# A change to a kernel

A Trainium2 kernel in raw Bass. Each change is traced through the code before it is run; then its result is given, and at the end why.

## The inputs

From the reference program:

~~~python
kernel_name = 'mk_gnn_preln_d4_gnn_r32_7aa908'
~~~

The reference program's inputs, by name, type and shape:

~~~text
x: float32 [1024, 128]
src: int32 [16384]
dst: int32 [16384]
edge_weight: float32 [16384]
L0_gnn_Wm1: float32 [256, 256]
L0_gnn_bm1: float32 [256]
L0_gnn_Wm2: float32 [256, 256]
L0_gnn_bm2: float32 [256]
L0_gnn_Wn1: float32 [512, 512]
L0_gnn_bn1: float32 [512]
L0_gnn_Wn2: float32 [512, 128]
L0_gnn_bn2: float32 [128]
L1_gnn_W0: float32 [128, 128]
L1_gnn_a_src0: float32 [4, 32]
L1_gnn_a_dst0: float32 [4, 32]
L1_gnn_b0: float32 [128]
L1_gnn_W1: float32 [128, 128]
L1_gnn_a_src1: float32 [4, 32]
L1_gnn_a_dst1: float32 [4, 32]
L1_gnn_b1: float32 [128]
L1_gnn_W2: float32 [128, 128]
L1_gnn_a_src2: float32 [4, 32]
L1_gnn_a_dst2: float32 [4, 32]
L1_gnn_b2: float32 [128]
L1_gnn_ln0_g: float32 [128]
L1_gnn_ln0_b: float32 [128]
L1_gnn_ln1_g: float32 [128]
L1_gnn_ln1_b: float32 [128]
L2_gnn_W: float32 [128, 128]
L2_gnn_b: float32 [128]
L3_gnn_W1: float32 [128, 128]
L3_gnn_b1: float32 [128]
L3_gnn_W2: float32 [128, 128]
L3_gnn_b2: float32 [128]
~~~

## The kernel

This version passes the check below. Parts that the changes do not touch are left out, as marked.

~~~python
from contextlib import ExitStack
import concourse.bass as bass
from concourse import mybir
from concourse.alu_op_type import AluOpType as ALU
P = 128
N, E, D = 1024, 16384, 128
NB = N // P
T = E // P
F2 = 2 * D
PAIR = 2 * P
NPAIR = E // PAIR + NB
NCH = 2 * NPAIR
NASK = NPAIR + 2
HEADS, C = 4, 32
CAP = 10
LN_EPS = 1e-5
SLOPE = 0.2
FRAC = 1.0 / 1024.0
FAR = -1e30
BANK = 512
fp32, bf16, fp16 = mybir.dt.float32, mybir.dt.bfloat16, mybir.dt.float16
i32, u32, i16 = mybir.dt.int32, mybir.dt.uint32, mybir.dt.int16
# ... lines 23 to 26 left out
        self.eng, self.sem, self.count, self.base = eng, sem, 0, 0
# ... lines 28 to 31 left out
def gnn_kernel(nc, I, out):
    ctx = ExitStack()
    with ctx:
        sems = {}
        def S(name):
            if name not in sems:
                sems[name] = ctx.enter_context(nc.semaphore(name))
            return sems[name]
        def sb(name, shape, dt=fp32):
            return ctx.enter_context(nc.sbuf_tensor(name, shape, dt))
        PS = ctx.enter_context(nc.psum_tensor("PS", [P, 8 * BANK], fp32))
        def bank(k, n=1):
# ... lines 44 to 50 stand in the diff
        notbefb = sb("notbefb", [P, P], bf16)
        ones = sb("ones", [P, P])
        onesb = sb("onesb", [P, P], bf16)
        x = sb("x", [P, NB, D])
        srci = sb("srci", [P, T], i32)
# ... lines 56 to 63 stand in the diff
        bm2r = sb("bm2r", [1, F2])
        h = sb("h", [P, NB, D + 1])
        hn = sb("hn", [P, NB, D])
        hnT = sb("hnT", [P, N])
        ssq = sb("ssq", [P, NB])
        nrm = sb("nrm", [P, NB])
        Ur = sb("Ur", [P, NB, D + 1])
        hT = sb("hT", [P, N])
        bst = sb("bst", [P, NB, 6])
        bmv = sb("bmv", [P, NB, 2])
        ve = sb("ve", [P, NB])
        sd = sb("sd", [P, NB])
        rstd = sb("rstd", [P, NB])
        rt = sb("rt", [P, NB])
        BT = sb("BT", [P, NB, N])
        bflat = BT[:].rearrange("p b n -> p (b n)")
        PQ = bflat[:, NB * N // 2:NB * N].rearrange("p (b t f) -> p b t f", b=NB, t=2)
# ... lines 81 to 89 stand in the diff
        pb = sb("pb", [P, NB])
        off = sb("off", [P, NB])
        pos = sb("pos", [P, T])
        posi = sb("posi", [P, T], i32)
        loi = sb("loi", [P, T], i32)
# ... lines 95 to 103 stand in the diff
        sew0 = sb("sew0", [P, NCH])
        sewv = sb("sewv", [P, NCH])
        sewb = sb("sewb", [P, NCH], bf16)
        ssrc = sb("ssrc", [P, NCH], i32)
# ... lines 108 to 110 left out
        srcl = sb("srcl", [P, NCH])
        dstf = sb("dstf", [P, NCH])
        valid = sb("valid", [P, NCH])
        rngp = sb("rngp", [P, 2, NCH])
        rngm = sb("rngm", [P, 2, NCH])
        rngf = sb("rngf", [P, 2, NPAIR])
        rngi = sb("rngi", [P, NPAIR], i32)
# ... lines 118 to 148 stand in the diff
        Acols = sb("Acols", [P, 3, 2 * HEADS])
# ... lines 150 to 176 stand in the diff
        b31 = sb("b31", [P, 1])
        b32 = sb("b32", [P, D])
        HP = msum[:].rearrange("p i n -> p (i n)").bitcast(bf16)[:, 0:3 * NB * (D + 1)]\
# ... lines 180 to 182 left out
        zT = TT[0]
        block = ctx.enter_context(nc.Block())
        @block.sync
        def _(eng):
            eng.dma_start(x[:], I["x"].rearrange("(b p) f -> p b f", p=P)).then_inc(S("x_loaded"), 16)
            eng.dma_start(srci[:], I["src"].rearrange("(p t) -> p t", t=T)).then_inc(S("edges_loaded"), 16)
            eng.dma_start(dsti[:], I["dst"].rearrange("(p t) -> p t", t=T)).then_inc(S("edges_loaded"), 16)
            eng.dma_start(ew, I["edge_weight"].rearrange("(p t) -> p t", t=T)).then_inc(S("edges_loaded"), 16)
            eng.dma_start(Wm1[:], I["L0_gnn_Wm1"].rearrange("(k p) n -> p k n", p=P)).then_inc(S("wm_loaded"), 16)
            eng.dma_start(Wm2[:], I["L0_gnn_Wm2"].rearrange("(k p) n -> p k n", p=P)).then_inc(S("wm_loaded"), 16)
            eng.dma_start(bm1[:], I["L0_gnn_bm1"].partition_broadcast(P)).then_inc(S("wm_loaded"), 16)
            eng.dma_start(bm2[:], I["L0_gnn_bm2"].rearrange("(a n) -> a n", a=1)).then_inc(S("wm_loaded"), 16)
            for l in range(3):
                eng.dma_start(Wg[:, l, :], I[f"L1_gnn_W{l}"]).then_inc(S("wg_loaded"), 16)
                for i, a in enumerate(("src", "dst")):
                    eng.dma_start(acol[:, l, i:i + 1], I[f"L1_gnn_a_{a}{l}"].rearrange("h (c o) -> (h c) o", o=1))\
# ... lines 199 to 206 stand in the diff
            eng.dma_start(Qtab.rearrange("(b p) f -> p b f", p=P), PQ[:, :, 1, :]).then_inc(S("tables_stored"), 16)
            eng.wait_ge(S("tables_stored"), 32)
            eng.dma_start(Wn2[:], I["L0_gnn_Wn2"].rearrange("(k p) n -> p k n", p=P)).then_inc(S("wn_loaded"), 16)
            for k in range(4):
                eng.dma_start(bn1[:, k:k + 1], I["L0_gnn_bn1"][k * P:(k + 1) * P].rearrange("(p o) -> p o", o=1))\
                   .then_inc(S("wn_loaded"), 16)
            eng.dma_start(bn2[:], I["L0_gnn_bn2"].partition_broadcast(P)).then_inc(S("wn_loaded"), 16)
            eng.dma_start(b2[:], I["L2_gnn_b"].partition_broadcast(P)).then_inc(S("w3_loaded"), 16)
            eng.dma_start(W3[:, 0, :], I["L3_gnn_W1"]).then_inc(S("w3_loaded"), 16)
            eng.dma_start(W3[:, 1, :], I["L3_gnn_W2"]).then_inc(S("w3_loaded"), 16)
            eng.dma_start(b31[:], I["L3_gnn_b1"].rearrange("(p o) -> p o", o=1)).then_inc(S("w3_loaded"), 16)
            eng.dma_start(b32[:], I["L3_gnn_b2"].partition_broadcast(P)).then_inc(S("w3_loaded"), 16)
            eng.wait_ge(S("gathers_over"), 1)
            eng.wait_ge(S("kept_out"), NB)
            eng.dma_start(Wn1, I["L0_gnn_Wn1"].rearrange("(k p) n -> p k n", p=P)).then_inc(S("wn_loaded"), 16)
# ... lines 222 to 225 left out
        def _(eng):
# ... lines 227 to 255 left out
            g.partition_all_reduce(rngm[:].rearrange("p a c -> p (a c)"), rngp[:].rearrange("p a c -> p (a c)"),
                                   P, bass.bass_isa.ReduceOp.max).then_inc(S("spans_reduced"), 1)
# ... lines 258 to 265 left out
                eng.wait_ge(S("slot0_landed"), 64 * i + 64)
                g.sem_inc(S("gathered"), 1)
            eng.wait_ge(S("slot1_landed"), 64 * rounds)
# ... lines 269 to 274 stand in the diff
            def layernorm(k):
                eng.wait_ge(S(f"{k}_var"), 1)
                a.activation(sd[:], ve[:], ACT.Sqrt).then_inc(S(f"{k}_sd"), 1)
            layernorm("ln0")
# ... lines 279 to 284 left out
            a.activation(hT[:], bank(0, 2), ACT.Copy).then_inc(S("ln0_hT"), 1)
# ... lines 286 to 290 left out
            for b in range(NB):
                a.activation(hn[:, b, :], h[:, b, 0:D], ACT.Copy, scale=nrm[:, b:b + 1]).then_inc(S("hn_ready"), 1)
            eng.wait_ge(S("hn_Tp"), 1)
            a.activation(hnT[:], bank(0, 2), ACT.Copy).then_inc(S("hnT_ready"), 1)
            for b in range(NB):
                eng.wait_ge(S("sim_done"), b + 1)
                a.activation(Esim[:, b, :], bank(2 + b % 2), ACT.Exp).then_inc(S("esim_ready"), 1)
            for b in range(NB):
                eng.wait_ge(S("u_done"), b + 1)
                a.activation(Ur[:, b, :], bank(b % 2)[:, 0:D + 1], ACT.Copy).then_inc(S("u_ready"), 1)
            eng.wait_ge(S("WgT_done"), 1)
            a.activation(WgT[:].rearrange("p l f -> p (l f)"), bank(4), ACT.Copy).then_inc(S("WgT_ready"), 1)
            a.activation(Wx[:, :, 0:D], Wg[:, 0:3, :], ACT.Copy).then_inc(S("Wx_ready"), 1)
# ... lines 304 to 309 left out
            a.activation(m1T[:].rearrange("p k e -> p (k e)"), bank(6), ACT.Relu).then_inc(S("m1_ready"), 1)
            def scaled_onehots(g):
# ... lines 312 to 315 left out
                a.activation(OHs32[:], OHs[:], ACT.Copy).then_inc(S("scaled_ready"), 1)
            with eng.Fori(0, NB) as b:
                g0 = eng.value_load(tabs[0:1, bass.ds(b, 1)], min_val=0, max_val=NPAIR - 2)
                end = eng.value_load(tabs[0:1, bass.ds(b + NB, 1)], min_val=1, max_val=NPAIR - 1)
                with eng.Fori(g0, end) as g:
# ... lines 321 to 324 left out
                    a.activation(m2s[:].rearrange("p k e -> p (k e)"), bank(7), ACT.Relu).then_inc(S("m2_ready"), 1)
                    eng.wait_ge(S("t_done"), g + 2)
                    a.activation(m1T[:].rearrange("p k e -> p (k e)"), bank(6), ACT.Relu).then_inc(S("m1_ready"), 1)
# ... lines 328 to 330 left out
                a.activation(msum[:, :, bass.ds(b * P, P)], bank(4)[:, 0:F2].rearrange("p (f n) -> p f n", f=2),
                             ACT.Copy)\
                    .then_inc(S("msum_out"), 1)
            for b in range(NB):
                eng.wait_ge(S("SKT_done"), b + 1)
                a.activation(SKT[:, :, b * P:(b + 1) * P],
                             bank(6 + b % 2).bitcast(bf16).rearrange("p (j n) -> p j n", j=NB), ACT.Copy,
                             scale=1.0 / FRAC).then_inc(S("SKT_ready"), 1)
# ... lines 339 to 344 stand in the diff
                a.activation(n1T[:, m, half * BANK:(half + 1) * BANK], bank(6 + i % 2), ACT.Relu, bias=bn1[:, m:m + 1])\
                    .then_inc(S("n1_ready"), 1)
# ... lines 347 to 385 stand in the diff
            transposed("ln5")
            eng.wait_ge(S("w3_loaded"), 80)
            for half in range(2):
                eng.wait_ge(S("z_done"), half + 1)
                a.activation(zT[:, half * BANK:(half + 1) * BANK], bank(6 + half), ACT.Relu, bias=b31[:])\
                    .then_inc(S("z_ready"), 1)
        @block.vector
        def _(eng):
            v = nc.vector
            link = Chain(eng, S("vector_chain"))
            def link_all(send):
                for b in range(NB):
                    last = send(b)
                link(last)
            def layernorm(k, src, dst, relu=True):
                link_all(lambda b: v.bn_stats(bst[:, b, :], src[:, b, :]))
                link_all(lambda b: v.bn_aggr(bmv[:, b, :], bst[:, b, :]))
                v.tensor_scalar(ve[:], bmv[:, :, 1], LN_EPS, None, ALU.add).then_inc(S(f"{k}_var"), 1)
                eng.wait_ge(S(f"{k}_sd"), 1)
                link(v.reciprocal(rstd[:], sd[:]))
                link(v.tensor_tensor(rt[:], rstd[:], rstd[:], ALU.mult))
                link(v.tensor_tensor(rt[:], rt[:], ve[:], ALU.mult))
                link(v.tensor_scalar(rt[:], rt[:], -0.5, 1.5, ALU.mult, ALU.add))
                link(v.tensor_tensor(rstd[:], rstd[:], rt[:], ALU.mult))
                link_all(lambda b: v.tensor_scalar(dst[:, b, 0:D], src[:, b, :], bmv[:, b, 0:1], rstd[:, b:b + 1],
# ... lines 411 to 416 stand in the diff
            link(v.memset(bm2p[:], 0.0))
            link(v.memset(h[:, :, D:D + 1], 1.0))
            eng.wait_ge(S("x_loaded"), 16)
            layernorm("ln0", x, h)
# ... lines 421 to 423 left out
            link_all(lambda b: v.tensor_scalar(H[:, b, :], blkf[:], float(b), None, ALU.is_equal))
# ... lines 425 to 434 left out
            v.tensor_copy(identb[:], ident[:]).then_inc(S("consts"), 1)
# ... lines 436 to 449 left out
            v.reciprocal(nrm[:], nrm[:]).then_inc(S("norms_inverted"), 1)
            eng.wait_ge(S("wg_loaded"), 16 * 17)
# ... lines 452 to 483 left out
            for t in range(T):
                u = t % RING
                if t >= RING:
                    eng.wait_ge(S("sort_free"), t - RING + 1)
# ... lines 488 to 491 left out
            eng.wait_ge(S("sort_free"), T)
# ... lines 493 to 495 left out
            v.tensor_scalar(sdst, paired(skey), N - 1, None, ALU.bitwise_and).then_inc(S("indices_ready"), 1)
            v.tensor_scalar(gsrc, paired(ssrc), 0, None, ALU.max).then_inc(S("indices_ready"), 1)
            v.tensor_copy(sewv[:], bank(5)[:, NCH:2 * NCH]).then_inc(S("sort_read"), 1)
# ... lines 499 to 505 left out
            v.tensor_tensor(rngp[:, 0, :], sew0[:], valid[:], ALU.mult).then_inc(S("spans_masked"), 1)
# ... lines 507 to 523 left out
            v.tensor_tensor(MS[:], G[:, 0, 0, :, :], G[:, 0, 1, :, :], ALU.add).then_inc(S("msg_ready"), 1)
# ... lines 525 to 550 left out
            v.tensor_tensor(MS[:], G[:, 1, 0, :, :], G[:, 1, 1, :, :], ALU.add).then_inc(S("msg_ready"), 1)
            with eng.Fori(0, NB) as b:
                g0 = eng.value_load(tabs[0:1, bass.ds(b, 1)], min_val=0, max_val=NPAIR - 2)
                end = eng.value_load(tabs[0:1, bass.ds(b + NB, 1)], min_val=1, max_val=NPAIR - 1)
                with eng.Fori(g0, end) as g:
# ... lines 556 to 571 left out
                    for k in range(2):
                        last = v.tensor_scalar(OHs[:, k, :], iotaN[:, 0:P], srcl[:, bass.ds(2 * g + 2 + k, 1)], None,
                                               ALU.is_equal)
                    last.then_inc(S("src_onehots"), 1)
                    eng.wait_ge(S("counts_added"), g + 2)
# ... lines 577 to 588 stand in the diff
            link(v.tensor_scalar(rden[:], rden[:], -1.0, None, ALU.mult))
            eng.wait_ge(S("SKT_done"), 1)
# ... lines 591 to 596 stand in the diff
            every = lambda ap: ap.unsqueeze(1).to_broadcast([P, NB, D])
            nodes = lambda k: bank(k, 2).rearrange("p (b f) -> p b f", f=D)
# ... lines 599 to 667 stand in the diff
                link(v.tensor_copy(HP[:, k, :, :], h[:] if k == 0 else Ur[:]))
                if k < 2:
                    link(v.tensor_tensor(Ur[:], h[:] if k == 0 else Ur[:], HP[:, k, :, :], ALU.subtract))
            v.tensor_copy(rank[:], rden[:, 0:2]).then_inc(S("HP_ready"), 1)
            eng.wait_ge(S("mean_done"), 1)
            link_all(lambda b: v.tensor_copy(cnt[:, b:b + 1],
                                             bank(4 + b // 3)[:, b % 3 * EXT + D:b % 3 * EXT + D + 1]))
            link(v.tensor_scalar(none[:], cnt[:], 1.0, -1.0, ALU.min, ALU.mult))
# ... lines 676 to 691 left out
            v.tensor_tensor(hT[:], hT[:], bank(4, 2), ALU.add).then_inc(S("wsum_ready"), 1)
# ... lines 693 to 696 left out
        def _(eng):
            t = nc.tensor
            def transpose_nodes(src, banks):
                for b in range(NB):
                    last = t.transpose(PS[:, banks * BANK + b * P:banks * BANK + (b + 1) * P], src[:, b, 0:D], ident[:])
                return last
# ... lines 703 to 705 left out
            t.matmul(bank(6)[:, NB:2 * NB], ones[:], tot[:], start=True, stop=True).then_inc(S("prefixed"), 1)
# ... lines 707 to 710 left out
            for b in range(NB):
                if b >= 2:
                    eng.wait_ge(S("PQ_ready"), b - 1)
                to = bank(2 + b % 2)
                t.matmul(to[:, 0:F2], hT[:, b * P:(b + 1) * P], Wm1[:, 0, :], start=True, stop=True)
                t.matmul(to[:, F2:2 * F2], hT[:, b * P:(b + 1) * P], Wm1[:, 1, :], start=True, stop=False)
                t.matmul(to[:, F2:2 * F2], ones[0:1, :], bm1[0:1, :], start=False, stop=True).then_inc(S("PQ_done"), 1)
# ... lines 718 to 723 left out
            def matched(b):
# ... lines 725 to 727 left out
                for i, m in enumerate(others):
                    col = b % (NB // 2) * P
# ... lines 730 to 732 left out
            for i in range(T):
                eng.wait_ge(S("sort_onehots"), i + 1)
                t.matmul(bank(5)[:, 0:2 * NCH], OHlo[:, i % RING, :], KV[:, i % RING, :, :].rearrange("p k c -> p (k c)"),
                         start=(i == 0), stop=(i == T - 1)).then_inc(S("sort_free"), 1)
# ... lines 737 to 748 left out
                if i == 96:
                    eng.wait_ge(S("wg_loaded"), 16 * 17)
# ... lines 751 to 772 left out
            def second_layer(k):
                to = bank(7)[:, k * F2:(k + 1) * F2]
# ... lines 775 to 789 left out
            with eng.Fori(0, NB) as b:
# ... lines 791 to 825 left out
                eng.wait_ge(S("counts_out"), b + 1)
# ... lines 827 to 843 left out
            for i in range(8):
                m, half = divmod(i, 2)
                if i >= 2:
                    eng.wait_ge(S("n1_ready"), i - 1)
                for c in range(4):
                    src = hT[:] if c == 0 else catT[c - 1]
                    last = t.matmul(bank(6 + i % 2), Wn1[:, c, m * P:(m + 1) * P], src[:, half * BANK:(half + 1) * BANK],
# ... lines 851 to 853 left out
            for b in range(NB):
                for m in range(4):
# ... lines 856 to 933 stand in the diff
                    for k in range(3):
                        w = D + 1 if k == 0 else D
                        last = t.matmul(bank(4 + b // 3)[:, b % 3 * EXT:b % 3 * EXT + w],
# ... lines 937 to 940 left out
            transpose_nodes(Y, 0).then_inc(S("agg_Tp"), 1)
# ... lines 942 to 982 left out
~~~

## The check

Each version is built for the chip and then run in the instruction-level simulator with its race detector on. The run must end, and the outputs must be finite and agree with the reference within bounds. A version can fail by a data race, a semaphore race, a deadlock, NaN or inf, wrong values, a read of memory that it has not written, or a refusal by the build. The simulator fills memory that was never written with NaN and refuses most reads of bytes that still belong to an earlier tile. The race detector takes semaphore waits and drains, with what follows from them, as order. Queue order serves between TensorE's matmuls and transposes, except in the row-tile case below; on another engine it does not order a compute instruction's write after an earlier compute instruction's read, whatever the distance. It also counts as data races, when nothing orders them, two engines on one PSUM bank and 32-partition quadrant, reads included; two matmuls from different row tiles of one tiling mode into one bank and quadrant; and two Pool instructions in which different Q7 cores both read or both write the same 16 partitions, the cores being counted from each operand's start partition. A wait on an engine's compute instruction covers its earlier compute instructions. Most reads of SBUF or PSUM bytes last written under another tensor's name are refused, padding included.

## Change 1, to the kernel above

~~~diff
--- before.py
+++ after.py
@@ -44,7 +44,8 @@
             return PS[:, k * BANK:(k + n) * BANK]
         pid = sb("pid", [P, 1])
         iota = sb("iota", [P, NCH])
-        iotaN = sb("iotaN", [P, N], fp16)
+        early = sb("early", [P, 2, 2 * F2])
+        iotaN = early[:, 0, :].bitcast(fp16)
         ident = sb("ident", [P, P])
         before = sb("before", [P, P])
         beforeb = sb("beforeb", [P, P], bf16)
@@ -56,8 +57,8 @@
         dsti = sb("dsti", [P, T], i32)
         carried = sb("carried", [P, 2, T])
         key, ew = carried[:, 0, :], carried[:, 1, :]
-        Wm1 = sb("Wm1", [P, 2, F2])
-        Wm2 = sb("Wm2", [P, 2, F2])
+        Wm = sb("Wm", [P, 2, 2, F2])
+        Wm1, Wm2 = Wm[:, 0, :, :], Wm[:, 1, :, :]
         bm1 = sb("bm1", [P, F2])
         bm2 = sb("bm2", [1, F2])
         bm2p = sb("bm2p", [P, F2], bf16)
@@ -81,9 +82,12 @@
         Esim = bflat[:, 0:NB * N // 2].rearrange("p (b n) -> p b n", b=NB)
         blki = sb("blki", [P, T], i32)
         blkf = sb("blkf", [P, T])
-        H = sb("H", [P, NB, T])
-        cs = sb("cs", [P, NB, T])
-        onesT = sb("onesT", [P, NB * T], bf16)
+        CT = sb("CT", [P, NB, N])
+        cflat = CT[:].rearrange("p b n -> p (b n)")
+        H = cflat[:, 0:N].rearrange("p (b t) -> p b t", b=NB)
+        cs = cflat[:, N:2 * N].rearrange("p (b t) -> p b t", b=NB)
+        onesT = cflat[:, 2 * N:2 * N + N // 2].bitcast(bf16)
+        CThigh = CT[:].bitcast(bf16).rearrange("p b (n t) -> p b n t", t=2)[:, :, :, 1]
         tot = sb("tot", [P, NB])
         npf = sb("npf", [P, NB])
         npi = sb("npi", [P, NB], i32)
@@ -95,9 +99,10 @@
         lo = sb("lo", [P, T])
         hi = sb("hi", [P, T])
         RING = 4
-        m2s = sb("m2s", [P, 2, F2])
+        late = sb("late", [P, 2, 2 * F2])
+        m2s = late[:, 0, :].rearrange("p (k f) -> p k f", k=2)
         OHlo = m2s[:].rearrange("p k f -> p (k f)").rearrange("p (r n) -> p r n", r=RING)
-        KV = sb("KV", [P, RING, 2, NCH])
+        KV = cflat[:, 3 * N:3 * N + RING * 2 * NCH].rearrange("p (r k c) -> p r k c", r=RING, k=2)
         tabs = sb("tabs", [P, 2 * NB + 1], i32)
         skey = sb("skey", [P, NCH], i32)
         sew = sb("sew", [P, 3, NCH])
@@ -118,31 +123,32 @@
         nfrom = sb("nfrom", [P, NPAIR])
         stg = sb("stg", [P, 2, 4], u32)
         G = sb("G", [P, 2, 2, 2, F2])
-        MS = sb("MS", [P, 2, F2])
-        m1T = sb("m1T", [P, 4, P])
-        OHs = sb("OHs", [P, 2, P], bf16)
-        OHs32 = sb("OHs32", [P, 2, P])
+        edge = sb("edge", [P, 2, 2 * F2])
+        MS = edge[:, 0, :].rearrange("p (k f) -> p k f", k=2)
+        m1T = edge[:, 1, :].rearrange("p (k e) -> p k e", k=4)
+        hots = sb("hots", [P, N], bf16)
+        OHs = hots[:, 0:PAIR].rearrange("p (k n) -> p k n", k=2)
+        OHe = hots[:, PAIR:N].rearrange("p (k j n) -> p k j n", k=2, j=3)
+        scratch = sb("scratch", [P, 2, PAIR])
+        OHs32, prod = (scratch[:, i, :].rearrange("p (k n) -> p k n", k=2) for i in range(2))
         OHc = sb("OHc", [P, 2, P], fp16)
-        OHe = sb("OHe", [P, 2, 3, P], bf16)
         OHd = sb("OHd", [P, 2, N + P], bf16)
-        prod = sb("prod", [P, 2, P])
         rank = sb("rank", [P, 2])
         keepv = sb("keepv", [P, 2])
         msum = sb("msum", [P, 2, N])
-        CT = sb("CT", [P, NB, N], i16)
         sqj = sb("sqj", [P, D])
         cntf = sb("cntf", [P, N])
         zeros = hn[:].rearrange("p b f -> p (b f)").bitcast(bf16)
         Ptab = nc.dram_tensor("Ptab", [N, F2], fp32, kind="Internal").ap()
         Qtab = nc.dram_tensor("Qtab", [N, F2], fp32, kind="Internal").ap()
         Wn1 = G[:].rearrange("p s t k f -> p (s t k f)").rearrange("p (k n) -> p k n", k=4)
-        Wn2 = sb("Wn2", [P, 4, D])
+        Wn2 = late[:, 1, :].rearrange("p (k n) -> p k n", k=4)
         bn1 = sb("bn1", [P, 4])
         bn2 = sb("bn2", [P, D])
         catT = [msum[:, 0, :], msum[:, 1, :], hnT[:]]
         n1T = sb("n1T", [P, 4, N])
         SK = n1T[:].rearrange("p m n -> p (m n)").bitcast(bf16).rearrange("p (b n) -> p b n", b=NB)
-        Wg = sb("Wg", [P, 4, D])
+        Wg = early[:, 1, :].rearrange("p (k n) -> p k n", k=4)
         WgT = sb("WgT", [P, 4, D])
         acol = sb("acol", [P, 3, 2])
         headm = sb("headm", [P, HEADS])
@@ -150,27 +156,36 @@
         EXT = D + 2 * HEADS
         Wx = sb("Wx", [P, 3, EXT])
         bg = sb("bg", [P, 3, D])
-        lng = sb("lng", [P, 2, D])
-        lnb = sb("lnb", [P, 2, D])
+        lng = sb("lng", [P, 2])
+        lnb = sb("lnb", [P, 2])
         identb = sb("identb", [P, P], bf16)
         HX = sb("HX", [P, NB, HEADS, C + 1])
         AL = sb("AL", [P, NB, 2 * HEADS])
         Sx = sb("Sx", [P, NB, HEADS])
-        zl = sb("zl", [P, NB, HEADS])
-        lz = sb("lz", [P, NB, HEADS])
         Aall = sb("Aall", [P, NB, HEADS])
-        Ball = sb("Ball", [P, NB, HEADS])
+        nmr = sb("nmr", [P, NB])
+        s2n = sb("s2n", [P, NB, HEADS])
         s8 = sb("s8", [P, NB, HEADS])
         s2 = sb("s2", [P, NB, HEADS])
         rden = sb("rden", [P, NB])
         mask = n1T[:].rearrange("p m n -> p (m n)").bitcast(bf16).rearrange("p (b n) -> p b n", b=NB)
         SKT = sb("SKT", [P, NB, N], bf16)
-        TT = [H[:].rearrange("p b t -> p (b t)"), cs[:].rearrange("p b t -> p (b t)")]
-        Eb = [cntf[:], hnT[:]]
-        EC = [G[:, i, :, :, :].rearrange("p t k f -> p (t k f)") for i in range(2)]
-        Brow = msum
-        junk = [OHd[:, i, 0:N] for i in range(2)]
-        OT = KV[:].rearrange("p r k c -> p (r k c)")[0:C + 1, 0:N]
+        RINGS = 3
+        TT = [early[:].rearrange("p i f -> p (i f)"), late[:].rearrange("p i f -> p (i f)"),
+              Ur[:].rearrange("p b f -> p (b f)")[:, 0:N]]
+        Eb = [cntf[:], hnT[:], Wm[:].rearrange("p w k f -> p (w k f)")]
+        EC = [G[:, i, :, :, :].rearrange("p t k f -> p (t k f)") for i in range(2)]\
+            + [edge[:].rearrange("p i f -> p (i f)")]
+        Crow = msum
+        junk = [hots[:], scratch[:].rearrange("p i f -> p (i f)").bitcast(bf16)]
+        UNITS = HEADS * NB
+        Srow = lambda hd: 0 if hd == 0 else 6
+        Arow = lambda hd: 2 + 2 * (hd % 2)
+        on_dve = lambda n: n >= UNITS - NB and n % 2 == 1
+        POOLED = sum(not on_dve(n) for n in range(UNITS))
+        pooled = lambda n: sum(not on_dve(m) for m in range(n))
+        held = lambda n: n - pooled(n)
+        OT = OHd[:].rearrange("p k n -> p (k n)").bitcast(fp32)[0:C + 1, 0:N]
         Y = hn
         b2 = sb("b2", [P, D])
         W3 = sb("W3", [P, 2, D])
@@ -199,8 +214,10 @@
                        .then_inc(S("wg_loaded"), 16)
                 eng.dma_start(bg[:, l, :], I[f"L1_gnn_b{l}"].partition_broadcast(P)).then_inc(S("wg_loaded"), 16)
             for l in range(2):
-                eng.dma_start(lng[:, l, :], I[f"L1_gnn_ln{l}_g"].partition_broadcast(P)).then_inc(S("wg_loaded"), 16)
-                eng.dma_start(lnb[:, l, :], I[f"L1_gnn_ln{l}_b"].partition_broadcast(P)).then_inc(S("wg_loaded"), 16)
+                eng.dma_start(lng[:, l:l + 1], I[f"L1_gnn_ln{l}_g"].rearrange("(p o) -> p o", o=1))\
+                   .then_inc(S("wg_loaded"), 16)
+                eng.dma_start(lnb[:, l:l + 1], I[f"L1_gnn_ln{l}_b"].rearrange("(p o) -> p o", o=1))\
+                   .then_inc(S("wg_loaded"), 16)
             eng.dma_start(Wg[:, 3, :], I["L2_gnn_W"]).then_inc(S("wg_loaded"), 16)
             eng.wait_ge(S("PQ_ready"), NB)
             eng.dma_start(Ptab.rearrange("(b p) f -> p b f", p=P), PQ[:, :, 0, :]).then_inc(S("tables_stored"), 16)
@@ -269,6 +286,15 @@
             g.sem_inc(S("gathered"), 1)
             eng.wait_ge(S("slot0_landed"), 64 * rounds)
             g.sem_inc(S("gathers_over"), 1)
+            for l in range(3):
+                for n in range(UNITS):
+                    if on_dve(n):
+                        continue
+                    eng.wait_ge(S("gat_exp"), POOLED * l + pooled(n) + 1)
+                    if n >= RINGS:
+                        eng.wait_ge(S("gat_pv"), UNITS * l + n - RINGS + 1)
+                    g.tensor_tensor(EC[n % RINGS], Eb[pooled(n) % RINGS], CT[:, n % NB, :], ALU.mult)\
+                     .then_inc(S("gat_ec"), 1)
         @block.scalar
         def _(eng):
             a = nc.scalar
@@ -339,6 +365,7 @@
             eng.wait_ge(S("catT_done"), 1)
             a.activation(catT[2], bank(4, 2), ACT.Copy).then_inc(S("catT_ready"), 1)
             eng.wait_ge(S("wn_loaded"), 16 * 7)
+            eng.wait_ge(S("loops_added"), 1)
             for i in range(8):
                 m, half = divmod(i, 2)
                 eng.wait_ge(S("n1_done"), i + 1)
@@ -347,39 +374,64 @@
             def transposed(k):
                 eng.wait_ge(S(f"{k}_Tp"), 1)
                 a.activation(hT[:], bank(0, 2), ACT.Copy).then_inc(S(f"{k}_hT"), 1)
+            def to_gat(k, gain, shift):
+                eng.wait_ge(S(f"{k}_scaled"), 1)
+                for b in range(NB // 2, NB):
+                    a.activation(h[:, b, 0:D], (x if k == "ln1" else Y)[:, b, :], ACT.Identity, bias=nmr[:, b:b + 1],
+                                 scale=rstd[:, b:b + 1]).then_inc(S("normed_act"), 1)
+                for half in range(2):
+                    eng.wait_ge(S(f"{k}_Tp"), half + 1)
+                    a.activation(hT[:, half * BANK:(half + 1) * BANK], bank(half), ACT.Relu, bias=shift, scale=gain)\
+                        .then_inc(S(f"{k}_hT"), 1)
             layernorm("ln1")
-            transposed("ln1")
+            to_gat("ln1", 1.0, 0.0)
             for l in range(3):
-                k = f"g{l}"
+                def distances(hd):
+                    eng.wait_ge(S("gat_rowD_done"), HEADS * l + hd + 1)
+                    a.activation(Crow[:, hd % 2, :], bank(Arow(hd), 2), ACT.Copy, scale=SLOPE - 1.0)\
+                        .then_inc(S("gat_rowC"), 1)
+                distances(0)
                 eng.wait_ge(S("gat_ext_done"), l + 1)
                 for i, nb in enumerate((3, 3, 2)):
                     ext = bank(4 + i)[:, 0:nb * EXT].rearrange("p (b c) -> p b c", c=EXT)
+                    a.activation(AL[:, 3 * i:3 * i + nb, :], ext[:, :, D:EXT], ACT.Copy)
                     a.activation(HX[:, 3 * i:3 * i + nb, :, 0:C], ext[:, :, 0:D].rearrange("p b (h c) -> p b h c", c=C),
-                                 ACT.Copy)
-                    a.activation(AL[:, 3 * i:3 * i + nb, :], ext[:, :, D:EXT], ACT.Copy).then_inc(S("gat_ext"), 1)
+                                 ACT.Copy).then_inc(S("gat_ext"), 1)
+                distances(1)
                 def sums_out(hd):
-                    eng.wait_ge(S("gat_pv"), HEADS * NB * l + NB * (hd + 1))
                     if hd:
                         eng.wait_ge(S("sumsT"), HEADS * l + hd)
-                    a.activation(OT, bank(6, 2)[0:C + 1, :], ACT.Copy).then_inc(S("sums"), 1)
-                for hd in range(HEADS):
-                    if hd >= 2:
-                        eng.wait_ge(S("gat_tt"), HEADS * NB * l + NB * (hd - 1))
-                    eng.wait_ge(S("gat_rowB_done"), HEADS * l + hd + 1)
-                    a.activation(Brow[:, hd % 2, :], bank(4, 2), ACT.Copy).then_inc(S("gat_rowB"), 1)
-                    for j in range(NB):
-                        n = NB * hd + j
-                        if hd and j == 1:
-                            sums_out(hd - 1)
-                        eng.wait_ge(S("gat_tt"), HEADS * NB * l + n + 1)
-                        if n >= 2:
-                            eng.wait_ge(S("gat_ec"), HEADS * NB * l + n - 1)
-                        a.activation(Eb[n % 2], TT[n % 2], ACT.Exp, bias=s2[:, j, hd:hd + 1])\
-                            .then_inc(S("gat_exp"), 1)
+                    eng.wait_ge(S("gat_pv_half"), HEADS * l + hd + 1)
+                    a.activation(OT[:, 0:BANK], bank(0)[0:C + 1, :], ACT.Copy).then_inc(S("sums"), 1)
+                    eng.wait_ge(S("gat_pv"), UNITS * l + NB * (hd + 1))
+                    a.activation(OT[:, BANK:N], bank(1)[0:C + 1, :], ACT.Copy).then_inc(S("sums"), 1)
+                def exponentials(n):
+                    eng.wait_ge(S("gat_bounded"), POOLED * l + pooled(n) + 1)
+                    a.activation(Eb[pooled(n) % RINGS], Eb[pooled(n) % RINGS], ACT.Exp, bias=1.0, scale=-1.0)\
+                        .then_inc(S("gat_exp"), 1)
+                for n in range(UNITS):
+                    hd, j = divmod(n, NB)
+                    eng.wait_ge(S("gat_tt"), UNITS * l + n + 1)
+                    if on_dve(n):
+                        if held(n):
+                            eng.wait_ge(S("gat_ec_dve"), (UNITS - POOLED) * l + held(n))
+                        a.activation(bank(6, 2), TT[n % RINGS], ACT.Exp, bias=s2[:, j, hd:hd + 1])\
+                            .then_inc(S("gat_exp_dve"), 1)
+                    else:
+                        if pooled(n) >= RINGS:
+                            eng.wait_ge(S("gat_ec"), POOLED * l + pooled(n) - RINGS + 1)
+                        a.activation(Eb[pooled(n) % RINGS], TT[n % RINGS], ACT.Relu, bias=s2n[:, j, hd:hd + 1], scale=-1.0)\
+                            .then_inc(S("gat_bounded"), 1)
+                    if n and not on_dve(n - 1):
+                        exponentials(n - 1)
+                    if hd and j == 3:
+                        sums_out(hd - 1)
+                    if hd and j == 4 and hd + 1 < HEADS:
+                        distances(hd + 1)
                 sums_out(HEADS - 1)
                 if l < 2:
                     layernorm(f"ln{l + 2}")
-                    transposed(f"ln{l + 2}")
+                    to_gat(f"ln{l + 2}", lng[:, l:l + 1], lnb[:, l:l + 1])
             layernorm("ln4")
             transposed("agg")
             layernorm("ln5")
@@ -411,6 +463,20 @@
                                                    ALU.subtract, ALU.mult))
                 if relu:
                     v.tensor_scalar(dst[:, :, 0:D], dst[:, :, 0:D], 0.0, None, ALU.max).then_inc(S(f"{k}_h"), 1)
+            def to_gat(k, src):
+                link_all(lambda b: v.bn_aggr(bmv[:, b, :], bst[:, b, :]))
+                v.tensor_scalar(ve[:], bmv[:, :, 1], LN_EPS, None, ALU.add).then_inc(S(f"{k}_var"), 1)
+                eng.wait_ge(S(f"{k}_sd"), 1)
+                link(v.reciprocal(rstd[:], sd[:]))
+                link(v.tensor_tensor(rt[:], rstd[:], rstd[:], ALU.mult))
+                link(v.tensor_tensor(rt[:], rt[:], ve[:], ALU.mult))
+                link(v.tensor_scalar(rt[:], rt[:], -0.5, 1.5, ALU.mult, ALU.add))
+                link(v.tensor_tensor(rstd[:], rstd[:], rt[:], ALU.mult))
+                v.scalar_tensor_tensor(nmr[:], bmv[:, :, 0], -1.0, rstd[:], ALU.mult, ALU.mult)\
+                    .then_inc(S(f"{k}_scaled"), 1)
+                for b in range(NB // 2):
+                    v.tensor_scalar(h[:, b, 0:D], src[:, b, :], bmv[:, b, 0:1], rstd[:, b:b + 1],
+                                    ALU.subtract, ALU.mult).then_inc(S("normed_dve"), 1)
             link(v.memset(ones[:], 1.0))
             link(v.memset(onesb[:], 1.0))
             link(v.memset(onesT[:], 1.0))
@@ -577,12 +643,13 @@
                     for k in range(2):
                         v.tensor_scalar(OHd[:, k, 0:N], iotaN[:], dstf[:, bass.ds(2 * g + 2 + k, 1)], None, ALU.is_equal)
                 eng.wait_ge(S("pair_done"), end + 1)
-                v.tensor_copy(cntf[:], bank(0, 2)).then_inc(S("counts_out"), 1)
+                ct = CT[:, bass.ds(b, 1), :].rearrange("p o n -> p (o n)")
+                whole = cntf[:, 0:N // 2].bitcast(i16)
+                v.tensor_copy(ct, bank(0, 2)).then_inc(S("counts_out"), 1)
                 eng.wait_ge(S("counts_out"), b + 1)
-                ct = CT[:, bass.ds(b, 1), :].rearrange("p o n -> p (o n)")
-                v.tensor_copy(ct, cntf[:]).then_inc(S("ct_out"), 1)
+                v.tensor_copy(whole, ct).then_inc(S("ct_out"), 1)
                 eng.wait_ge(S("ct_out"), b + 1)
-                v.tensor_tensor(SK[:, bass.ds(b, 1), :].rearrange("p o n -> p (o n)"), cntf[:], ct, ALU.subtract)\
+                v.tensor_tensor(SK[:, bass.ds(b, 1), :].rearrange("p o n -> p (o n)"), ct, whole, ALU.subtract)\
                     .then_inc(S("kept_out"), 1)
                 eng.wait_ge(S("kept_out"), b + 1)
             link(v.reciprocal(rden[:], Ur[:, :, D]))
@@ -591,6 +658,7 @@
             for b in range(NB):
                 v.scalar_tensor_tensor(hn[:, b, :], Ur[:, b, 0:D], rden[:, b:b + 1], h[:, b, 0:D], ALU.mult, ALU.add)\
                     .then_inc(S("u_final"), 1)
+            link_all(lambda b: v.tensor_tensor(CT[:, b, :], CT[:, b, :], SK[:, b, :], ALU.subtract))
             link_all(lambda b: v.tensor_tensor(CT[:, b, b * P:(b + 1) * P], CT[:, b, b * P:(b + 1) * P], ident[:],
                                                ALU.add))
             v.tensor_copy(rank[:], rden[:, 0:2]).then_inc(S("loops_added"), 1)
@@ -599,69 +667,80 @@
             eng.wait_ge(S("n2_done"), 1)
             link(v.tensor_tensor(Ur[:, :, 0:D], nodes(0), every(bn2[:]), ALU.add))
             link(v.scalar_tensor_tensor(x[:], Ur[:, :, 0:D], 0.0, x[:], ALU.max, ALU.add))
-            layernorm("ln1", x, h)
+            link_all(lambda b: v.bn_stats(bst[:, b, :], x[:, b, :]))
+            to_gat("ln1", x)
             for i in range(NB):
                 eng.wait_ge(S("maskT_done"), i + 1)
-                v.tensor_scalar(mask[:, i, :], bank(2 * (i % 2)).bitcast(i16), 0.5, FAR, ALU.is_lt, ALU.mult)\
+                v.tensor_scalar(mask[:, i, :], bank(2 + i % 2).bitcast(i16), 0.5, FAR, ALU.is_lt, ALU.mult)\
                     .then_inc(S("mask_ready"), 1)
             eng.wait_ge(S("mask_ready"), NB)
             for l in range(3):
-                k = f"g{l}"
-                for hd in range(HEADS):
+                def maxima(hd, blocks):
                     eng.wait_ge(S("gat_rowS_done"), HEADS * l + hd + 1)
-                    for i in range(NB):
+                    for i in blocks:
                         n = NB * hd + i
                         if n >= 2:
-                            eng.wait_ge(S("gat_smax"), HEADS * NB * l + n - 1)
-                        v.tensor_tensor_reduce(junk[n % 2], bank(2 * (hd % 2), 2), mask[:, i, :], 1.0, 2 * FAR,
+                            eng.wait_ge(S("gat_smax"), UNITS * l + n - 1)
+                        v.tensor_tensor_reduce(junk[n % 2], bank(Srow(hd), 2), mask[:, i, :], 1.0, 2 * FAR,
                                                ALU.add, ALU.max, Sx[:, i, hd:hd + 1]).then_inc(S("gat_smax"), 1)
-                eng.wait_ge(S("gat_smax"), HEADS * NB * l + NB * HEADS)
+                def columns(hd):
+                    eng.wait_ge(S("gat_smax"), UNITS * l + NB * (hd + 1))
+                    dcol = AL[:, :, HEADS + hd]
+                    d8, below = (bank(Srow(hd))[:, i * NB:(i + 1) * NB] for i in range(2))
+                    link(v.tensor_scalar(d8, dcol, 1.0 - SLOPE, None, ALU.mult))
+                    link(v.scalar_tensor_tensor(below, Sx[:, :, hd], -SLOPE, d8, ALU.mult, ALU.add))
+                    v.scalar_tensor_tensor(Aall[:, :, hd], Sx[:, :, hd], -1.0, below, ALU.mult, ALU.min)                        .then_inc(S("cols_ready"), 1)
+                def divide(hd, half):
+                    o = bank(Arow(hd))[:, 0:NB * (C + 1)].rearrange("p (b c) -> p b c", c=C + 1)[:, half, :]
+                    link(v.reciprocal(rden[:, half], o[:, :, C]))
+                    return v.tensor_tensor(Y[:, half, hd * C:(hd + 1) * C], o[:, :, 0:C],
+                                           rden[:, half].unsqueeze(2).to_broadcast([P, half.stop - half.start, C]),
+                                           ALU.mult)
+                maxima(0, range(NB))
                 eng.wait_ge(S("gat_ext"), 3 * l + 3)
-                dcol = AL[:, :, HEADS:2 * HEADS]
-                link(v.tensor_tensor(zl[:], dcol, Sx[:], ALU.add))
-                link(v.scalar_tensor_tensor(lz[:], zl[:], SLOPE, zl[:], ALU.mult, ALU.max))
-                link(v.tensor_tensor(Aall[:], dcol, lz[:], ALU.subtract))
-                link(v.scalar_tensor_tensor(Ball[:], dcol, SLOPE, lz[:], ALU.mult, ALU.subtract))
                 link(v.tensor_scalar(s8[:], AL[:, :, 0:HEADS], 1.0 - SLOPE, None, ALU.mult))
-                v.tensor_scalar(s2[:], AL[:, :, 0:HEADS], SLOPE, None, ALU.mult).then_inc(S("cols_ready"), 1)
-                eng.wait_ge(S("cols_ready"), l + 1)
-                def weighted(n):
-                    eng.wait_ge(S("gat_exp"), HEADS * NB * l + n + 1)
-                    if n >= 2:
-                        eng.wait_ge(S("gat_pv"), HEADS * NB * l + n - 1)
-                    v.scalar_tensor_tensor(EC[n % 2], Eb[n % 2], 2.0, CT[:, n % NB, :], ALU.min, ALU.mult)\
-                        .then_inc(S("gat_ec"), 1)
-                def divide(hd):
-                    eng.wait_ge(S("sumsT"), HEADS * l + hd + 1)
-                    o = bank(4)[:, 0:NB * (C + 1)].rearrange("p (b c) -> p b c", c=C + 1)
-                    link(v.reciprocal(rden[:], o[:, :, C]))
-                    v.tensor_tensor(Y[:, :, hd * C:(hd + 1) * C], o[:, :, 0:C],
-                                    rden[:].unsqueeze(2).to_broadcast([P, NB, C]), ALU.mult)\
-                        .then_inc(S("head_divided"), 1)
-                    eng.wait_ge(S("head_divided"), HEADS * l + hd + 1)
-                for n in range(NB * HEADS):
+                link(v.tensor_scalar(s2[:], AL[:, :, 0:HEADS], SLOPE, None, ALU.mult))
+                link(v.tensor_scalar(s2n[:], AL[:, :, 0:HEADS], -SLOPE, 1.0, ALU.mult, ALU.add))
+                columns(0)
+                for n in range(UNITS):
                     hd, j = divmod(n, NB)
                     if j == 0:
                         eng.wait_ge(S("gat_rowA_done"), HEADS * l + hd + 1)
-                        eng.wait_ge(S("gat_rowB"), HEADS * l + hd + 1)
-                    if n >= 2:
-                        eng.wait_ge(S("gat_exp"), HEADS * NB * l + n - 1)
-                    v.scalar_tensor_tensor(TT[n % 2], bank(2 * (hd % 2), 2), s8[:, j, hd:hd + 1], Brow[:, hd % 2, :],
-                                           ALU.add, ALU.max).then_inc(S("gat_tt"), 1)
-                    if n:
-                        weighted(n - 1)
-                    if j == 3 and hd:
-                        divide(hd - 1)
-                weighted(NB * HEADS - 1)
-                divide(HEADS - 1)
-                link(v.tensor_tensor(Y[:], Y[:], every(bg[:, l, :]), ALU.add))
+                        eng.wait_ge(S("gat_rowC"), HEADS * l + hd + 1)
+                    if n >= RINGS and on_dve(n - RINGS):
+                        eng.wait_ge(S("gat_exp_dve"), (UNITS - POOLED) * l + held(n - RINGS) + 1)
+                    elif n >= RINGS:
+                        eng.wait_ge(S("gat_bounded"), POOLED * l + pooled(n - RINGS) + 1)
+                    v.scalar_tensor_tensor(TT[n % RINGS], Crow[:, hd % 2, :], s8[:, j, hd:hd + 1], bank(Arow(hd), 2),
+                                           ALU.max, ALU.add).then_inc(S("gat_tt"), 1)
+                    if hd + 1 < HEADS and j < 6:
+                        maxima(hd + 1, ((0,), (1, 2), (3,), (4, 5), (6,), (7,))[j])
+                        if j == 5:
+                            columns(hd + 1)
+                    if on_dve(n - 1):
+                        eng.wait_ge(S("gat_exp_dve"), (UNITS - POOLED) * l + held(n))
+                        eng.wait_ge(S("gat_pv"), UNITS * l + n - RINGS)
+                        v.scalar_tensor_tensor(EC[(n - 1) % RINGS], bank(6, 2), 2.0, CT[:, (n - 1) % NB, :],
+                                               ALU.min, ALU.mult).then_inc(S("gat_ec_dve"), 1)
+                    if hd and j == 3:
+                        eng.wait_ge(S("sumsT"), HEADS * l + hd)
+                        divide(hd - 1, slice(0, NB)).then_inc(S("head_divided"), 1)
+                eng.wait_ge(S("gat_exp_dve"), (UNITS - POOLED) * (l + 1))
+                eng.wait_ge(S("gat_pv"), UNITS * l + UNITS - RINGS)
+                v.scalar_tensor_tensor(EC[(UNITS - 1) % RINGS], bank(6, 2), 2.0, CT[:, NB - 1, :],
+                                       ALU.min, ALU.mult).then_inc(S("gat_ec_dve"), 1)
+                for i in range(2):
+                    half = slice(i * NB // 2, (i + 1) * NB // 2)
+                    eng.wait_ge(S("last_sumsT"), 2 * l + i + 1)
+                    link(divide(HEADS - 1, half))
+                    if l == 2:
+                        link(v.tensor_tensor(x[:, half, :], x[:, half, :], Y[:, half, :], ALU.add))
+                    else:
+                        for b in range(half.start, half.stop):
+                            last = v.bn_stats(bst[:, b, :], Y[:, b, :])
+                        link(last)
                 if l < 2:
-                    layernorm(f"ln{l + 2}", Y, h, relu=False)
-                    hf = h[:, :, 0:D]
-                    link(v.tensor_tensor(hf, hf, every(lng[:, l, :]), ALU.mult))
-                    link(v.tensor_tensor(hf, hf, every(lnb[:, l, :]), ALU.add))
-                    v.tensor_scalar(hf, hf, 0.0, None, ALU.max).then_inc(S(f"ln{l + 2}_h"), 1)
-            link(v.tensor_tensor(x[:], x[:], Y[:], ALU.add))
+                    to_gat(f"ln{l + 2}", Y)
             layernorm("ln4", x, h)
             eng.wait_ge(S("ln4_h"), 1)
             for k in range(3):
@@ -856,78 +935,95 @@
                     last = t.matmul(PS[:, b * P:(b + 1) * P], n1T[:, m, b * P:(b + 1) * P], Wn2[:, m, :],
                                     start=(m == 0), stop=(m == 3))
             last.then_inc(S("n2_done"), 1)
-            eng.wait_ge(S("ln1_h"), 1)
-            transpose_nodes(h, 0).then_inc(S("ln1_Tp"), 1)
-            eng.wait_ge(S("ln1_hT"), 1)
+            def normed(k, turn):
+                for half in range(2):
+                    for i in range(NB // 2):
+                        b = half * NB // 2 + i
+                        eng.wait_ge(S("normed_act" if half else "normed_dve"), turn * NB // 2 + i + 1)
+                        last = t.transpose(PS[:, b * P:(b + 1) * P], h[:, b, 0:D], ident[:])
+                    last.then_inc(S(f"{k}_Tp"), 1)
+            normed("ln1", 0)
             eng.wait_ge(S("loops_added"), 1)
             for i in range(NB):
                 if i >= 2:
                     eng.wait_ge(S("mask_ready"), i - 1)
                 for j in range(NB):
-                    last = t.transpose(bank(2 * (i % 2)).bitcast(bf16)[:, j * P:(j + 1) * P],
-                                       CT[:, j, i * P:(i + 1) * P].bitcast(bf16), identb[:])
+                    last = t.transpose(bank(2 + i % 2).bitcast(bf16)[:, j * P:(j + 1) * P],
+                                       CThigh[:, j, i * P:(i + 1) * P], identb[:])
                 last.then_inc(S("maskT_done"), 1)
             eng.wait_ge(S("mask_ready"), NB)
             eng.wait_ge(S("Wx_ready"), 2)
             for l in range(3):
-                k = f"g{l}"
+                k = f"ln{l + 1}"
                 if l:
-                    eng.wait_ge(S(f"ln{l + 1}_h"), 1)
-                    transpose_nodes(h, 0).then_inc(S(f"ln{l + 1}_Tp"), 1)
-                    eng.wait_ge(S(f"ln{l + 1}_hT"), 1)
-                for b in range(NB):
-                    last = t.matmul(bank(4 + b // 3)[:, b % 3 * EXT:(b % 3 + 1) * EXT], hT[:, b * P:(b + 1) * P],
-                                    Wx[:, l, :], start=True, stop=True)
-                last.then_inc(S("gat_ext_done"), 1)
-                for hd in range(HEADS):
-                    if hd >= 2:
-                        eng.wait_ge(S("gat_smax"), HEADS * NB * l + NB * (hd - 1))
-                    for half in range(2):
-                        last = t.matmul(bank(2 * (hd % 2) + half),
-                                        Wx[:, l, D + hd:D + hd + 1].to_broadcast([P, P]),
-                                        hT[:, half * BANK:(half + 1) * BANK], start=True, stop=True)
-                    last.then_inc(S("gat_rowS_done"), 1)
-                eng.wait_ge(S("cols_ready"), l + 1)
-                eng.wait_ge(S("gat_ext"), 3 * l + 3)
+                    normed(k, l)
+                def row(to, col, half):
+                    return t.matmul(bank(to + half), Wx[:, l, D + col:D + col + 1].to_broadcast([P, P]),
+                                    hT[:, half * BANK:(half + 1) * BANK], start=True, stop=True)
+                def sources(hd):
+                    row(Srow(hd), hd, 0)
+                    row(Srow(hd), hd, 1).then_inc(S("gat_rowS_done"), 1)
+                def distances(hd):
+                    row(Arow(hd), HEADS + hd, 0)
+                    row(Arow(hd), HEADS + hd, 1).then_inc(S("gat_rowD_done"), 1)
                 def rows(hd):
-                    if hd:
-                        eng.wait_ge(S("gat_rowB"), HEADS * l + hd)
-                    if hd >= 2:
-                        eng.wait_ge(S("gat_tt"), HEADS * NB * l + NB * (hd - 1))
+                    eng.wait_ge(S("cols_ready"), HEADS * l + hd + 1)
+                    eng.wait_ge(S("gat_rowC"), HEADS * l + hd + 1)
                     for b in range(NB):
-                        last = t.matmul(PS[:, 4 * BANK + b * P:4 * BANK + (b + 1) * P],
-                                        Ball[:, b, hd:hd + 1].to_broadcast([P, P]), ident[:], start=True, stop=True)
-                    last.then_inc(S("gat_rowB_done"), 1)
-                    for b in range(NB):
-                        to = 2 * (hd % 2) * BANK + b * P
+                        to = Arow(hd) * BANK + b * P
                         last = t.matmul(PS[:, to:to + P], Aall[:, b, hd:hd + 1].to_broadcast([P, P]), ident[:],
                                         start=True, stop=True)
                     last.then_inc(S("gat_rowA_done"), 1)
-                def sums_transposed(hd):
-                    eng.wait_ge(S("sums"), HEADS * l + hd + 1)
-                    eng.wait_ge(S("gat_rowB"), HEADS * l + min(hd + 2, HEADS))
-                    for i in range(NB):
-                        last = t.transpose(bank(4)[:, i * (C + 1):(i + 1) * (C + 1)], OT[:, i * P:(i + 1) * P],
+                def sums_transposed(hd, half):
+                    for i in range(half * NB // 2, (half + 1) * NB // 2):
+                        last = t.transpose(bank(Arow(hd))[:, i * (C + 1):(i + 1) * (C + 1)], OT[:, i * P:(i + 1) * P],
                                            ident[0:C + 1, 0:C + 1])
-                    last.then_inc(S("sumsT"), 1)
+                    return last
+                eng.wait_ge(S(f"{k}_hT"), 1)
+                row(Srow(0), 0, 0)
+                eng.wait_ge(S(f"{k}_hT"), 2)
+                row(Srow(0), 0, 1).then_inc(S("gat_rowS_done"), 1)
+                distances(0)
+                for b in range(NB):
+                    to = bank(4 + b // 3)[:, b % 3 * EXT:(b % 3 + 1) * EXT]
+                    t.matmul(to, hT[:, b * P:(b + 1) * P], Wx[:, l, :], start=True, stop=False)
+                    last = t.matmul(to[:, 0:D], ones[0:1, :], bg[0:1, l, :], start=False, stop=True)
+                last.then_inc(S("gat_ext_done"), 1)
+                eng.wait_ge(S("gat_ext"), 3 * l + 3)
+                distances(1)
+                sources(1)
                 rows(0)
-                rows(1)
-                for n in range(NB * HEADS):
+                for n in range(UNITS):
                     hd, j = divmod(n, NB)
                     if j == 0 and hd:
-                        eng.wait_ge(S("sums"), HEADS * l + hd)
-                    eng.wait_ge(S("gat_ec"), HEADS * NB * l + n + 1)
+                        eng.wait_ge(S("sums"), 2 * (HEADS * l + hd))
+                    if on_dve(n):
+                        eng.wait_ge(S("gat_ec_dve"), (UNITS - POOLED) * l + held(n) + 1)
+                    else:
+                        eng.wait_ge(S("gat_ec"), POOLED * l + pooled(n) + 1)
                     for half in range(2):
-                        last = t.matmul(bank(6 + half)[0:C + 1, :], HX[:, j, hd, :],
-                                        EC[n % 2][:, half * BANK:(half + 1) * BANK],
+                        last = t.matmul(bank(half)[0:C + 1, :], HX[:, j, hd, :],
+                                        EC[n % RINGS][:, half * BANK:(half + 1) * BANK],
                                         start=(j == 0), stop=(j == NB - 1))
+                        if j == NB - 1 and half == 0:
+                            last.then_inc(S("gat_pv_half"), 1)
                     last.then_inc(S("gat_pv"), 1)
                     if j == 0 and hd:
-                        sums_transposed(hd - 1)
-                    if j == 3 and hd and hd + 1 < HEADS:
-                        eng.wait_ge(S("head_divided"), HEADS * l + hd)
+                        eng.wait_ge(S("gat_tt"), UNITS * l + NB * hd)
+                        sums_transposed(hd - 1, 0)
+                        sums_transposed(hd - 1, 1).then_inc(S("sumsT"), 1)
+                    if j == 1 and hd and hd + 1 < HEADS:
+                        eng.wait_ge(S("head_divided"), (HEADS - 1) * l + hd)
+                        distances(hd + 1)
+                    if j == 2 and hd + 1 < HEADS:
                         rows(hd + 1)
-                sums_transposed(HEADS - 1)
+                        if hd + 2 < HEADS:
+                            sources(hd + 2)
+                eng.wait_ge(S("sums"), 2 * HEADS * l + 2 * HEADS - 1)
+                eng.wait_ge(S("gat_tt"), UNITS * l + UNITS)
+                sums_transposed(HEADS - 1, 0).then_inc(S("last_sumsT"), 1)
+                eng.wait_ge(S("sums"), 2 * HEADS * l + 2 * HEADS)
+                sums_transposed(HEADS - 1, 1).then_inc(S("last_sumsT"), 1)
             eng.wait_ge(S("HP_ready"), 1)
             for b in range(NB):
                 for j in range(NB):
~~~

### Trace

1. The hunks in order.
- `early` [P,2,512] holds iotaN and Wg.
- `Wm` holds Wm1 and Wm2.
- CT becomes fp32 [P,8,1024] and hosts H, cs, onesT and KV. CThigh is new.
- `late` holds m2s and Wn2, `edge` holds MS and m1T, `hots` and `scratch` host the one-hots.
- lng/lnb become [P,2] columns.
- TT, Eb and EC get rings of 3. Crow, UNITS, POOLED, held and the bank maps Srow and Arow are new; junk and OT move to other buffers.
- Sync: the lng/lnb loads change.
- Pool: EC products, signalled by `gat_ec`.
- ACT: a `loops_added` wait, `to_gat`, `distances`, `sums_out` and `exponentials`.
- DVE: `to_gat`, the CT/SK split, maxima in pieces, `columns`, `divide`, and products for odd late units (`gat_ec_dve`).
- PE: `normed`, mask transposes in banks 2 and 3, rows, PV in banks 0 and 1, `sumsT`, `last_sumsT`, `pv_half`.

2. Shapes. iotaN is 512 fp32 = 1024 fp16, and Wg is 4*128 = 512. In CT, H takes 0:1024, cs 1024:2048, onesT 2048:2560 as 1024 bf16, and KV starts at 3072 with 4*2*144 = 1152 elements, ending at 4224 of 8192. OT needs 1024 fp32 and OHd holds 2304 bf16 = 1152 fp32. hots is 256+768 = 1024 bf16. All fit. CT grows by 16 KiB while H, cs, onesT and KV give back about 14.5 KiB and lng and lnb about 2 KiB, so the total does not grow.

3. Does `early`, overwritten by TT[0], lose Wg data still needed? Wx and WgT are copied before the layers. Whether the final layer reads Wg[:, 3, :] directly lies in lines left out, so it stays undecided.

4. DMA count for `wg_loaded`: 3*(1+2+1) + 2*2 + 1 = 17, matching `16 * 17`. Unchanged.

5. CT split. `v.tensor_copy(ct, bank(0, 2))`, then `whole` as i16, then SK = ct - whole, each behind a wait. Later CT - SK restores integers under a link. CThigh reads the upper half of each fp32: 0 gives bits 0 and 1.0 gives 0x3F80, so `is_lt 0.5` on i16 works. A transposed row is 8*128 bf16 = 2 KiB, one bank, and `mask_ready` at i-1 guards reuse. Sound.

6. Arithmetic. Aall = min(-S, 0.8d - 0.2S) equals d - leaky(d+S). TT = max(-0.8d, 0.8s) + A and the exponent adds 0.2s, giving leaky(s+d) - leaky(S+d). Pool units compute exp(1 - relu(1 - t)) = exp(min(t,1)), which is harmless for t <= 0. The bias in the ext matmul survives because weights sum to one. Values agree.

7. Pool operands. `g.tensor_tensor(EC[...], Eb[...], CT[...], ALU.mult)` touches SBUF only; the Trainium skill's PSUM page bars GpSimd from PSUM, and no PSUM operand appears here. Before writing an EC slot at n >= 3 it waits `gat_pv` at n-2, which covers unit n-3. Eb reuse waits `gat_ec` at pooled(n)-2. Both close.

8. The DVE units are 25, 27, 29 and 31, so POOLED = 28. At n=26 the wait is `gat_exp_dve` 4l+1 and `gat_pv` 32l+23 (unit 22, same EC slot 1). Unit 31 waits 32l+29, which covers unit 28, slot 1. Bank 6/7 reuse by ACT at 27 waits `gat_ec_dve` 4l+1, supplied at DVE n=26. Correct counts.

9. Banks. distances(2) into 2/3 follows `head_divided`; sums_transposed(0) into bank 2 follows `gat_tt` 32l+8. sources(2) into 6/7 comes after rows(1), whose `cols_ready` wait covers the last read and scratch write there. `gat_rowC` covers ACT's read before rows overwrites. The PSUM bank collision the Trainium skill's PSUM page warns of is kept out here.

10. Layer 0, head boundary at n=8. ACT runs sums_out(0) at n=11, bringing `sums` to 2. PE n=8 proceeds and increments `sumsT` to 1. DVE n=11 waits `sumsT` >= HEADS*0+1 = 1, divides, and `head_divided` becomes 1. PE n=9 waits 3*0+1 = 1. It runs. At n=16 and n=24 `sumsT` becomes 2 and 3, and at n=19 and n=27 `head_divided` 2 and 3.

11. How many increments does `sumsT` receive per layer? The line is `sums_transposed(hd - 1, 1).then_inc(S("sumsT"), 1)` under `if j == 0 and hd`, so only hd = 1, 2, 3: three. The fourth head now uses `then_inc(S("last_sumsT"), 1)`, twice. The removed code incremented `sumsT` inside `sums_transposed` for all four heads. After layer 0 the value is 3.

12. Consumers of `sumsT`: ACT `eng.wait_ge(S("sumsT"), HEADS * l + hd)` and DVE `eng.wait_ge(S("sumsT"), HEADS * l + hd)`. Both still step by 4 per layer. `head_divided` on PE was stepped by `(HEADS - 1) * l + hd`, and it has three increments per layer, which agrees.

13. Layer 1. ACT sums_out(0) has hd=0, so it skips the `sumsT` wait; `sums` goes from 8 to 10. PE n=8 waits `sums` >= 2*(4+1) = 10, passes, and `sumsT` becomes 4. DVE at n=11 waits `sumsT` >= 4*1+1 = 5. The next increment is PE n=16. PE at n=9 waits `head_divided` >= 3*1+1 = 4, while it holds 3, and the fourth comes only from the DVE line after the blocked wait. PE waits on DVE and DVE waits on PE.

14. Could another increment raise `sumsT` to 5? No other printed PE line of the layer adds to `sumsT`, and the layer code is printed whole. ACT and Pool run dry behind `gat_tt`. The cycle does not depend on timing.

15. The certain event is the cycle in layer 1, unit 11 on DVE against unit 9 on PE. It precedes any output, so a possible loss of Wg[:, 3, :] would come later. No earlier race was found in the printed lines. The forecast is a deadlock.

Verdict before the run: it deadlocks (chance of passing: 3 in 100).

### Result

The version failed with a data race.

~~~text
PsumBankConflict: PSUM bank conflict (core 0): PE WRITE(PS) and the earlier DVE READ(PS) both use PSUM bank 4, partitions 0-31, and nothing orders them: the earlier instruction is DVE instruction #1436 and engine PE is only synchronized with DVE instructions through #1434.
Prior Instruction I-2354 : DVE TensorTensor wait:S[vector_chain]>=111 out=[dt.float32@hn_set+96:[[1024, 128], [128, 4], [1, 32]]] in=[dt.float32@PS_set+2048:[[4096, 128], [33, 4], [1, 32]], dt.float32@rden_set:[[8, 128], [1, 4], [0, 32]]] op=AluOpType.mult  update:S[vector_chain]++1
Current Instruction I-4032 :  PE Matmult wait:S[sums]>=8 out=[dt.float32@PS_set+2180:[[4096, 128], [1, 33]]] in=[dt.float32@ident_set:[[128, 33], [1, 33]], dt.float32@OHd_set+512:[[1152, 33], [1, 128]]] start_tensor_calc=True stop_tensor_calc=True is_transpose=True tile_size=(64, 128) tile_position=(0, 0) 
~~~

## Trying a fix

At the end of layer 0, DVE #1436 is the multiply of `divide(HEADS - 1, half)` for half 0: it reads PS from 2048, bank 4, and writes `hn_set+96`, head 3. PE I-4032, waiting `sums` >= 8, writes 2180 = 2048 + 4*33: the first transpose of half 1, same bank. PE's `gat_tt` wait precedes both divides; the first `last_sumsT` releases DVE, yet nothing returns to PE. The added split starts this overlap; disjoint columns do not help. Half 1 can wait for DVE's release or go to another bank. Bank 5 is free after `gat_tt` reaches `UNITS * l + UNITS` and keeps the overlap. Steps 11 to 13 also hold: `sumsT` gains three per layer, while ACT and DVE count by `HEADS`; both need `HEADS - 1`.

~~~diff
--- before.py
+++ after.py
@@ -401,5 +401,5 @@
                 def sums_out(hd):
                     if hd:
-                        eng.wait_ge(S("sumsT"), HEADS * l + hd)
+                        eng.wait_ge(S("sumsT"), (HEADS - 1) * l + hd)
                     eng.wait_ge(S("gat_pv_half"), HEADS * l + hd + 1)
                     a.activation(OT[:, 0:BANK], bank(0)[0:C + 1, :], ACT.Copy).then_inc(S("sums"), 1)
@@ -691,6 +691,6 @@
                     link(v.scalar_tensor_tensor(below, Sx[:, :, hd], -SLOPE, d8, ALU.mult, ALU.add))
                     v.scalar_tensor_tensor(Aall[:, :, hd], Sx[:, :, hd], -1.0, below, ALU.mult, ALU.min)                        .then_inc(S("cols_ready"), 1)
-                def divide(hd, half):
-                    o = bank(Arow(hd))[:, 0:NB * (C + 1)].rearrange("p (b c) -> p b c", c=C + 1)[:, half, :]
+                def divide(hd, half, step=0):
+                    o = bank(Arow(hd) + step)[:, 0:NB * (C + 1)].rearrange("p (b c) -> p b c", c=C + 1)[:, half, :]
                     link(v.reciprocal(rden[:, half], o[:, :, C]))
                     return v.tensor_tensor(Y[:, half, hd * C:(hd + 1) * C], o[:, :, 0:C],
@@ -724,5 +724,5 @@
                                                ALU.min, ALU.mult).then_inc(S("gat_ec_dve"), 1)
                     if hd and j == 3:
-                        eng.wait_ge(S("sumsT"), HEADS * l + hd)
+                        eng.wait_ge(S("sumsT"), (HEADS - 1) * l + hd)
                         divide(hd - 1, slice(0, NB)).then_inc(S("head_divided"), 1)
                 eng.wait_ge(S("gat_exp_dve"), (UNITS - POOLED) * (l + 1))
@@ -733,5 +733,5 @@
                     half = slice(i * NB // 2, (i + 1) * NB // 2)
                     eng.wait_ge(S("last_sumsT"), 2 * l + i + 1)
-                    link(divide(HEADS - 1, half))
+                    link(divide(HEADS - 1, half, i))
                     if l == 2:
                         link(v.tensor_tensor(x[:, half, :], x[:, half, :], Y[:, half, :], ALU.add))
@@ -975,7 +975,7 @@
                                         start=True, stop=True)
                     last.then_inc(S("gat_rowA_done"), 1)
-                def sums_transposed(hd, half):
+                def sums_transposed(hd, half, step=0):
                     for i in range(half * NB // 2, (half + 1) * NB // 2):
-                        last = t.transpose(bank(Arow(hd))[:, i * (C + 1):(i + 1) * (C + 1)], OT[:, i * P:(i + 1) * P],
+                        last = t.transpose(bank(Arow(hd) + step)[:, i * (C + 1):(i + 1) * (C + 1)], OT[:, i * P:(i + 1) * P],
                                            ident[0:C + 1, 0:C + 1])
                     return last
@@ -1024,5 +1024,5 @@
                 sums_transposed(HEADS - 1, 0).then_inc(S("last_sumsT"), 1)
                 eng.wait_ge(S("sums"), 2 * HEADS * l + 2 * HEADS)
-                sums_transposed(HEADS - 1, 1).then_inc(S("last_sumsT"), 1)
+                sums_transposed(HEADS - 1, 1, 1).then_inc(S("last_sumsT"), 1)
             eng.wait_ge(S("HP_ready"), 1)
             for b in range(NB):
~~~

Half 0 stays in bank 4 and half 1 goes to bank 5, whose last row reads `gat_tt` covers; the next layer reuses both only after `normed_dve`, which follows both divides. No memory is added. With three `sumsT` increments per layer, the waits reach 4 to 6 and 7 to 9 and the cycle is gone. The main remaining risk is `Wg[:, 3, :]`, overwritten through `early`, if a left-out line reads it late. Otherwise the printed counts close. Chance of passing: 79 in 100.

The patched version passed the check.

The run confirms that all three layers now finish without a race and with agreeing values; the patched version was not run on a chip. The patch cures the fault: half 1 has its own bank, and the overlap of its transposes with DVE's first divide is kept, with no added wait. The two `sumsT` edits rest on the count alone, since no run tested them apart from the bank change. If a left-out line reads `Wg` late, it did no harm in this check; the printed lines do not settle whether one does.

## Why change 1 failed

The deciding rule, which the check and the Trainium skill's PSUM page share, goes by bank and 32-partition quadrant, so two engines need an order there whatever columns they touch. In the old kernel one `sumsT` followed all eight transposes of a head, so `divide` began after the last write.

The second fault's rule is that a wait on a running count must step per layer by the increments that one layer makes. The old `sumsT` made `HEADS` of them; the change left three.

A chip would be harmed if the two bank accesses overlap: that PSUM page reports a collision error and mostly wrong data for colliding reads, even at disjoint columns.

The trace in hindsight. Step 9 went wrong with "The PSUM bank collision the Trainium skill's PSUM page warns of is kept out here". It checked the handovers of the row banks and the first head's sums, never the two halves of the last head. Step 11 quoted the `last_sumsT` split but only counted it, and step 15 then declared "No earlier race was found". Asking what each of the two signals lets start, and what the second half itself waits for, was enough. The race lies in layer 0, before anything in layer 1.

The deadlock of steps 11 to 14 follows from the code, but it was not run, because the race stopped the run first. The patched version does not have it: both waits use `(HEADS - 1) * l + hd`. Calling it the first failure was the error.

To carry over. When a transfer through one PSUM bank is split into halves with a signal after each, check whether the reader released by the first signal can meet the writer of the second half in the same bank and quadrant, and do so before ranking a fault that arises only in a later loop trip.
